# A change to a kernel

A Trainium2 kernel in Tile for eight cores. Each change is traced through the code before it is run; then its result is given, and at the end why.

## The inputs

From the reference program:

~~~python
kernel_name = 'mk_hybrid_d1_jaxref_r8_02353d'
~~~

The reference program's inputs, by name, type and shape, before any split over the cores:

~~~text
L0_attn_a_u: bfloat16 [16, 256, 128]
L0_attn_a_A_log: bfloat16 [64]
L0_attn_a_D: bfloat16 [128]
L0_attn_a_C_re: bfloat16 [128, 64]
L0_attn_a_C_im: bfloat16 [128, 64]
L0_attn_a_log_dt: bfloat16 [128]
L0_attn_b_W_attn: bfloat16 [768, 128]
L0_attn_b_W_proj: bfloat16 [128, 512]
L0_ffn_Wg: bfloat16 [128, 8]
L0_ffn_bg: bfloat16 [8]
L0_ffn_W1: bfloat16 [8, 128, 256]
L0_ffn_b1: bfloat16 [8, 256]
L0_ffn_W2: bfloat16 [8, 256, 128]
L0_ffn_b2: bfloat16 [8, 128]
~~~

## The kernel

This version passes the check below. Parts that the changes do not touch are left out, as marked.

~~~python
import math
import ml_dtypes
import numpy as np
import concourse.bass as bass
import concourse.tile as tile
from concourse import mybir
BF = mybir.dt.bfloat16
F32 = mybir.dt.float32
U32 = mybir.dt.uint32
I32 = mybir.dt.int32
PEAK = 38.0
ACT = mybir.ActivationFunctionType
ALU = mybir.AluOpType
AX = mybir.AxisListType
PE = mybir.EngineType.PE
ENG = mybir.EngineType
bf16 = ml_dtypes.bfloat16
def input_shard_spec():
    return {"L0_attn_a_u": (("core_a", "core_b", "hbm"), None, None)}
def _tables():
    k = np.arange(256)[:, None].astype(np.float64)
    l = np.arange(256)[None, :].astype(np.float64)
    ang = (2 * k + 1) * (2 * l + 1) * np.pi / 1024
    sym = np.stack([np.cos(ang), np.sin(ang)], 0)
    cs = sym.transpose(1, 0, 2).reshape(128, 2, 2, 256)
    th = (2 * k + 1) * l * np.pi / 512
    fk = np.stack([np.cos(th), np.sin(th)], 0) / 256.0
    fk = fk.reshape(2, 128, 2, 256).transpose(3, 0, 2, 1)
    fk = fk.reshape(32, 8, 4, 128).transpose(0, 2, 1, 3).reshape(32, 8 * 512)
    fk = np.tile(fk[None], (4, 1, 1)).reshape(128, 8 * 512)
    p = np.arange(128)
    bm = (p[:, None] // 32 == np.arange(4)[None, :]).astype(np.float64)
# ... lines 33 to 47 stand in the diff
    out = outs[0]
    x_in = ins["L0_attn_a_u"]
    cs_np, fk_np, f32_np, bfc_np = _tables()
    cs_d = nc.inline_tensor(cs_np, name="cs_tab")
    fk_d = nc.inline_tensor(fk_np, name="fk_tab")
    f32_d = nc.inline_tensor(f32_np, name="f32_tab")
    bfc_d = nc.inline_tensor(bfc_np, name="bfc_tab")
    with tc.sbuf_pool(name="const", bufs=1) as cp, tc.sbuf_pool(name="work", bufs=1) as wp:
        alog = cp.tile([128, 1], BF, name="alog")
        for h, q in enumerate((nc.scalar, nc.gpsimd)):
            q.dma_start(alog[64 * h:64 * h + 64, :], ins["L0_attn_a_A_log"][:].unsqueeze(1))
        ldt = cp.tile([128, 128], BF, name="ldt")
        nc.sync.dma_start(ldt[:], ins["L0_attn_a_log_dt"][:].partition_broadcast(128))
        nc.scalar.preload_act_table_set("natural_log_exp_and_others")
        xx = cp.tile([128, 2, 2, 128], BF, name="xx")
        nc.sync.dma_start(xx[:].rearrange("p b c m -> p b (c m)"), x_in.rearrange("b (p c) m -> p b (c m)", c=2))
# ... lines 64 to 81 stand in the diff
        hm = f32c[:, 12:20]
        h16 = f32c[:, 20:36]
        nc.sync.dma_start(fk[:, 0:2], fkv[:, 0:2])
        dbc = cp.tile([128, 128], BF, name="dbc")
        nc.sync.dma_start(dbc[:], ins["L0_attn_a_D"][:].partition_broadcast(128))
        wa = cp.tile([128, 6, 128], BF, name="wa")
        nc.sync.dma_start(wa[:], ins["L0_attn_b_W_attn"].rearrange("(s o) c -> o s c", o=128))
        wpr = cp.tile([128, 4, 128], BF, name="wpr")
        nc.sync.dma_start(wpr[:], ins["L0_attn_b_W_proj"].rearrange("c (s k) -> c s k", s=4))
        wgr = cp.tile([128, 8], BF, name="wgr")
        nc.sync.dma_start(wgr[:], ins["L0_ffn_Wg"][:, :])
        wgb = cp.tile([128, 8], BF, name="wgb")
        nc.sync.dma_start(wgb[:], ins["L0_ffn_Wg"][127, :].partition_broadcast(128))
        wg = cp.tile([128, 2, 8], BF, name="wg")
        nc.gpsimd.memset(wg[:, 1, :], 0.0)
        nc.sync.dma_start(wg[127:128, 0, :], ins["L0_ffn_bg"][:].unsqueeze(0))
        w1r = cp.tile([128, 8, 256], BF, name="w1r")
        nc.sync.dma_start(w1r[0:127], ins["L0_ffn_W1"][:, 0:127, :].rearrange("e d h -> d e h"))
        w1l = cp.tile([128, 8, 256], BF, name="w1l")
        nc.sync.dma_start(w1l[:], ins["L0_ffn_W1"][:, 127, :].partition_broadcast(128))
        w1 = cp.tile([128, 8, 256], BF, name="w1")
        nc.sync.dma_start(w1[127:128], ins["L0_ffn_b1"][:, :].unsqueeze(0))
        w2 = cp.tile([128, 16, 128], BF, name="w2")
        nc.sync.dma_start(w2[:], ins["L0_ffn_W2"].rearrange("e (c p) d -> p (e c) d", p=128))
        b2 = cp.tile([8, 128], BF, name="b2")
        nc.sync.dma_start(b2[:], ins["L0_ffn_b2"][:, :])
        jv = wp.tile([128, 40], F32, name="jv")
        nc.gpsimd.iota(jv[:, 0:32], [[-8, 32]], base=0, channel_multiplier=0, allow_small_or_imprecise_dtypes=True)
        nc.gpsimd.iota(jv[:, 32:40], [[-1, 8]], base=0, channel_multiplier=0, allow_small_or_imprecise_dtypes=True)
        eps = wp.tile([128, 1], F32, name="eps")
        nc.vector.memset(eps[:], 1e-5)
        warm = wp.tile([128, 512], BF, name="warm")
        nc.vector.memset(warm[:], 0.0)
        kd = wp.tile([128, 8, 4, 32], BF, name="kd")
        nc.vector.memset(kd[:, :, :, 16:32], 0.0)
        vmt = [wp.tile([128, 2, 544], BF, name="vm%d" % b) for b in range(2)]
        vzt = [wp.tile([128, 544], BF, name="vz%d" % b) for b in range(2)]
        vm = [t_[:, :, 0:512].rearrange("p t (j x) -> p t j x", j=4) for t_ in vmt]
        vz = [t_[:, 0:512].rearrange("p (j x) -> p j x", j=4) for t_ in vzt]
        xnc = {n: wp.tile([128, 2, 128], BF, name=n + "xn") for n in ("m1a", "m1b", "m2a", "m2b")}
        def ln_bn(src, pfx):
            st = wp.tile([128, 2, 6], F32, name=pfx + "st")
            for t in range(2):
                nc.vector.bn_stats(st[:, t, :], src[:, t, :])
            return st
        def ln_aggr(st, pfx):
            mv = wp.tile([128, 2, 2], F32, name=pfx + "mv")
            for t in range(2):
                nc.vector.bn_aggr(mv[:, t, :], st[:, t, :])
            return mv
        def ln_stats(src, pfx):
            return ln_aggr(ln_bn(src, pfx), pfx)
        def ln_rstd(mv, pfx):
            rs = wp.tile([128, 2], F32, name=pfx + "rs")
            nc.scalar.activation(rs[:], mv[:, :, 1], ACT.Ln, bias=eps[:])
            nc.scalar.activation(rs[:], rs[:], ACT.Exp, scale=-0.5)
            return rs
        mhalf = wp.tile([128, 2], F32, name="mhalf")
        nc.vector.memset(mhalf[:], -0.5)
        def pool_rstd(mv, pfx):
            rs = wp.tile([128, 2], F32, name=pfx + "rs")
            nc.gpsimd.tensor_scalar(rs[:], mv[:, :, 1], 1e-5, None, ALU.add)
            nc.gpsimd.tensor_tensor(rs[:], rs[:], mhalf[:], ALU.pow)
            return rs
        def ln_apply(eng, src, dst, mv, rs, m=128):
            for t in range(2):
                eng.tensor_scalar(dst[:, t, 0:m], src[:, t, 0:m], mv[:, t, 0:1], rs[:, t:t + 1],
                                  ALU.subtract, ALU.mult)
        def layernorm(src, dst, pfx, m=128):
            mv = ln_stats(src, pfx)
# ... lines 152 to 157 stand in the diff
            kf = pk.tile([128, 4, 128], F32, name="kf")
            def heat(n):
                for _ in range(n):
                    nc.tensor.matmul(kf[:].rearrange("p a b -> p (a b)"), lhsT=warm[:, 0:128], rhs=warm[:],
                                     start=True, stop=True)
            heat(8)
            nega = wp.tile([128, 1], F32, name="nega")
            dtg = wp.tile([128, 16, 4], F32, name="dtg")
            for h in range(2):
                ps = slice(64 * h, 64 * h + 64)
                nc.scalar.activation(dtg[ps], ldt[ps, :].rearrange("p (mi g) -> p g mi", mi=4)[:, 16 * h:16 * h + 16, :],
                                     ACT.Exp)
            nc.scalar.activation(nega[:], alog[:], ACT.Exp)
            ar1 = wp.tile([128, 64, 32], F32, name="ar1")
            ar2 = wp.tile([128, 64, 8], F32, name="ar2")
            dtf = dtg[:].rearrange("p g m -> p (g m)").unsqueeze(2)
            e1 = wp.tile([128, 16, 128], BF, name="e1")
            e2 = wp.tile([128, 64, 8], BF, name="e2")
            e2c = wp.tile([128, 16, 4, 8], BF, name="e2c")
            u = wp.tile([128, 2, 2, 128], BF, name="u")
            def ar1_part(eng, q):
                s = slice(16 * q, 16 * q + 16)
                eng.tensor_tensor(ar1[:, s, :], dtf[:, s].to_broadcast([128, 16, 32]),
                                  jv[:, 0:32].unsqueeze(1).to_broadcast([128, 16, 32]), ALU.mult)
            def e1_part(q):
                nc.scalar.activation(e1[:].rearrange("p g x -> p (g x)")[:, 512 * q:512 * q + 512],
                                     ar1[:, 16 * q:16 * q + 16, :].rearrange("p s a -> p (s a)"), ACT.Exp, scale=nega[:])
            ar1_part(nc.vector, 0)
            nc.gpsimd.tensor_tensor(ar2[:], dtf.to_broadcast([128, 64, 8]),
                                    jv[:, 32:40].unsqueeze(1).to_broadcast([128, 64, 8]), ALU.mult)
# ... lines 188 to 192 left out
            nc.scalar.activation(e2[:], ar2[:], ACT.Exp, scale=nega[:])
# ... lines 194 to 196 left out
            nc.tensor.transpose(ct0[:], cdup[:].rearrange("p h n -> p (h n)"), ident)
            heat(8)
            cts = wp.tile([128, 16, 4], BF, name="cts")
            for h in range(2):
                ps = slice(64 * h, 64 * h + 64)
                nc.vector.tensor_copy(cts[ps], ct0[ps, :].rearrange("p (mi g) -> p g mi", mi=4)[:, 16 * h:16 * h + 16, :])
            mvs = [ln_stats(x[b], "l%d" % b) for b in range(2)]
            nc.vector.tensor_tensor(e2c[:].rearrange("p g m b -> p (g m) b"), e2[:],
                                    cts[:].rearrange("p g m -> p (g m)").unsqueeze(2).to_broadcast([128, 64, 8]), ALU.mult)
            rss = [pool_rstd(mvs[b], "l%d" % b) for b in range(2)]
            ln_apply(nc.vector, x[0], u[:, 0], mvs[0], rss[0])
            for tl in xnc.values():
                nc.gpsimd.memset(tl[:, :, 127:128], 1.0)
            for b in range(2):
                for tl in (vmt[b], vzt[b]):
                    nc.gpsimd.memset(tl[:], 0.0)
# ... lines 213 to 220 left out
            for h in range(2):
                ps = slice(64 * h, 64 * h + 64)
                kp = pk.tile([128, 16, 4, 8], F32, name="kp", bufs=2)
                for g in range(16):
                    nc.tensor.matmul(kp[:, g].rearrange("p m b -> p (m b)"), lhsT=e1[ps, g, :],
                                     rhs=e2c[ps, g].rearrange("p m b -> p (m b)"), start=True, stop=True)
                if h == 0:
                    nc.vector.tensor_tensor(kd[:, :, :, 0:16].rearrange("p b m g -> p g m b"), kp[:],
                                            bm.unsqueeze(1).unsqueeze(3).to_broadcast([128, 16, 4, 8]), ALU.mult)
                else:
                    for m in range(4):
                        ps = slice(32 * m, 32 * m + 32)
                        nc.scalar.copy(kd[ps, :, m, 16:32].rearrange("p b g -> p g b"), kp[ps, :, m, :])
# ... lines 234 to 240 left out
            nc.vector.tensor_scalar(dbw[:], dbc[:], 1.0 / 256, None, ALU.mult)
            kfc = [pk.tile([128, 128], F32, name="kp", bufs=2) for _ in range(2)]
            for c in (2, 3, 0, 1):
# ... lines 244 to 247 left out
                if c == 3:
# ... lines 249 to 251 left out
                    nc.vector.tensor_tensor(pa[b][:, 2:4], ub[:, b, 2:4], k1[:, 2:4], ALU.mult)
                    nc.vector.tensor_tensor(pb[b][:, 0:2], ub[:, b, 0:2], k1[:, 2:4], ALU.mult)
# ... lines 254 to 258 left out
            for s in range(6):
                nc.tensor.transpose(wpv[:, 128 * s:128 * s + 128], wa[:, s, :], ident)
            for s in range(4):
                nc.tensor.transpose(wps2[:, s, :], wpr[:, s, :], ident)
            heat(2)
            nc.scalar.copy(wat[:], wpv[:, 0:768].rearrange("p (s c) -> p s c", s=6))
            nc.scalar.copy(wpt[:], wps2[:])
            yps = []
            for b in range(2):
                yp = pk.tile([128, 2, 128], F32, name="yp%d" % b)
                yps.append(yp)
                nc.vector.tensor_tensor(pa[b][:, 0:2], ub[:, b, 0:2], k1[:, 0:2], ALU.mult)
                if b == 0:
                    nc.vector.tensor_tensor(yy[b][:, 0:2], pa[b][:, 0:2], pa[b][:, 2:4], ALU.subtract)
                nc.vector.tensor_tensor(pb[b][:, 2:4], ub[:, b, 2:4], k1[:, 0:2], ALU.mult)
                if b == 0:
                    nc.vector.tensor_tensor(yy[b][:, 2:4], pb[b][:, 0:2], pb[b][:, 2:4], ALU.add)
                if b:
                    heat(3)
                    nc.vector.tensor_tensor(pa[b][:, 2:4], ub[:, b, 2:4], k1[:, 2:4], ALU.mult)
                    nc.vector.tensor_tensor(x1[0][:], x[0], yps[0][:], ALU.add)
                    mva = ln_stats(x1[0], "m1a")
                    nc.vector.tensor_tensor(pb[b][:, 0:2], ub[:, b, 0:2], k1[:, 2:4], ALU.mult)
                    nc.vector.tensor_tensor(yy[b][:, 0:2], pa[b][:, 0:2], pa[b][:, 2:4], ALU.subtract)
                    nc.vector.tensor_tensor(yy[b][:, 2:4], pb[b][:, 0:2], pb[b][:, 2:4], ALU.add)
                for lc in range(2):
                    for c in range(4):
                        nc.tensor.matmul(yp[:, lc], lhsT=cs[:, c % 2, c // 2, lc::2], rhs=yy[b][:, c],
                                         start=(c == 0), stop=(c == 3))
            nc.gpsimd.tensor_tensor(wgd[0:127], wgr[0:127], wgb[0:127], ALU.subtract)
            nc.gpsimd.tensor_copy(wg[0:127, 0, :], wgd[0:127])
# ... lines 290 to 295 stand in the diff
        x2 = [wp.tile([128, 2, 128], F32, name="x2_%d" % b) for b in range(2)]
        x3 = [wp.tile([128, 2, 128], F32, name="x3_%d" % b) for b in range(2)]
        scale = 1.0 / math.sqrt(8.0)
        with tc.psum_pool(name="ps", bufs=1, reuse_waits="tile") as pp, tc.manual_schedule(engines={PE}):
            def bank(name, shape=(128, 512), dt=F32, tag="a"):
                return pp.tile(list(shape), dt, tag=tag, name=name, bufs=2 if tag == "a" else 1)
            def big(name, shape):
                return pp.tile(list(shape), F32, tag="st", name=name, bufs=2)
            def heat2(n):
                hb = big("heat", (128, 2, 512))
                for i in range(n):
                    nc.tensor.matmul(hb[:, i % 2], lhsT=warm[:, 0:128], rhs=warm[:], start=True, stop=True)
            def ln_transpose(src, pfx, bg, xn=None, mv=None, split=False, hot=0):
                m = 128 if xn is None else 127
# ... lines 310 to 316 stand in the diff
                    yield
                if bg:
                    yield
                ln_apply(nc.vector, src, xn, mv, rs, m)
                if bg:
                    yield
                xt = wp.tile([128, 256], BF, name=pfx + "xt")
                tp = bank(pfx + "tp", (128, 2, 128), BF)
                for t in range(2):
                    nc.tensor.transpose(tp[:, t, :], xn[:, t, :], ident)
                if pfx in ("m1a", "m2b"):
                    heat2(2)
                dst = xt[:].rearrange("p (m t) -> p t m", t=2)
                if bg:
                    nc.vector.tensor_copy(dst, tp[:])
                else:
                    nc.scalar.copy(dst, tp[:])
                yield
                return xt
            def moe(xs, xo, pfx, bg, alt=False):
                xt = yield from ln_transpose(xs, pfx, bg, xnc[pfx], mva if pfx == "m1a" else None,
                                            hot=7 if pfx == "m2b" else 0)
                hs, ts, ys = {}, {}, {}
                sm = bank(pfx + "sm", (128, 2, 8), tag="a" if bg or alt else "v1")
# ... lines 341 to 343 left out
                def hidden(g, half=None):
                    if half is None:
                        hp = big(pfx + "hp", (128, 2, 2, 256))
                        h = wp.tile([128, 2, 2, 256], BF, name="h", bufs=4)
# ... lines 348 to 358 left out
                    if half == 0:
                        hs[g] = wp.tile([128, 2, 2, 256], BF, name="h", bufs=4)
                    hp = bank(pfx + "hp", (128, 2, 256))
# ... lines 362 to 365 left out
                def outp(g):
                    y = bank(pfx + "y", (128, 2, 2, 128))
                    h = hs.pop(g)
# ... lines 369 to 374 left out
                def scale_y(g):
                    tm = wp.tile([128, 4, 128], BF, name="tm", bufs=6)
                    nc.vector.tensor_tensor(tm[:], ys.pop(g)[:].rearrange("p i t m -> p (i t) m"),
                                            comb[:, 2 * g:2 * g + 2, :].rearrange("p e t -> p (e t)").unsqueeze(2)
                                            .to_broadcast([128, 4, 128]), ALU.mult)
# ... lines 380 to 386 left out
                if not bg:
                    nc.scalar.activation(ed[:], ed[:], ACT.Exp)
# ... lines 389 to 393 left out
                nc.vector.tensor_tensor(oh[:].rearrange("p t i e -> p (t i) e"),
                                        io8.unsqueeze(1).to_broadcast([128, 4, 8]),
                                        ixf[:].rearrange("p t i -> p (t i)").unsqueeze(2).to_broadcast([128, 4, 8]),
                                        ALU.is_equal)
                if bg:
# ... lines 399 to 402 left out
                    nc.scalar.activation(ed[:], ed[:], ACT.Exp)
# ... lines 404 to 408 left out
                sp = wp.tile([128, 2], F32, name=pfx + "sp")
                nc.vector.tensor_scalar(sp[:], ed[:], 1.0, None, ALU.add)
                w01 = wp.tile([128, 2], F32, name=pfx + "w01")
                nc.vector.reciprocal(w01[:], sp[:])
                tw = wp.tile([128, 2, 8], F32, name=pfx + "tw")
                for t in range(2):
                    nc.vector.scalar_tensor_tensor(tw[:, t], oh[:, t, 1], ed[:, t:t + 1], oh[:, t, 0], ALU.mult, ALU.add)
                comb = wp.tile([128, 8, 2], F32, name=pfx + "comb")
                nc.vector.tensor_tensor(comb[:].rearrange("p e t -> p t e"), tw[:],
                                        w01[:].unsqueeze(2).to_broadcast([128, 2, 8]), ALU.mult)
                cbb = wp.tile([128, 2, 8], BF, name=pfx + "cbb")
                nc.vector.tensor_copy(cbb[:], comb[:].rearrange("p e t -> p t e"))
                def comb_t():
                    ctp = bank(pfx + "ctp", (8, 2, 128), BF, tag="a" if bg or alt else "v1")
                    for t in range(2):
                        nc.tensor.transpose(ctp[:, t, :], cbb[:, t, :], ident)
# ... lines 425 to 427 left out
                def acc_b2():
                    for t in range(2):
                        nc.tensor.matmul(acc[:, t], lhsT=cbt[:, t, :], rhs=b2[:], start=(t == 0), stop=False,
                                         skip_group_check=True)
                def acc_g(g):
                    for i in range(2):
                        nc.tensor.matmul(acc[:].rearrange("p t m -> p (t m)"), lhsT=ident,
                                         rhs=ts[g][:, 2 * i:2 * i + 2].rearrange("p t m -> p (t m)"),
                                         start=False, stop=(g == 3 and i == 1), skip_group_check=True)
                if bg:
# ... lines 438 to 450 left out
                else:
# ... lines 452 to 468 left out
                    acc = bank(pfx + "acc", (128, 2, 128), tag="a" if alt else "v0")
# ... lines 470 to 474 left out
                    yield
                    if not alt:
                        outp(3)
                        scale_y(3)
                    acc_g(1)
                    acc_g(2)
                    yield
                    acc_g(3)
                if bg:
                    acc = bank(pfx + "acc", (128, 2, 128))
                    acc_b2()
                    for g in range(4):
                        acc_g(g)
                nc.vector.tensor_tensor(xo[:], xs[:], acc[:], ALU.add)
                yield
            xta = {}
            kbs = {}
# ... lines 492 to 497 stand in the diff
                xta[b] = xt
                qt[b] = wp.tile([128, 4, 256], BF, name="qt%d" % b)
                kt[b] = wp.tile([128, 8, 256], BF, name="kt%d" % b)
                kb = kbs[b] = wp.tile([128, 256], BF, name="kb%d" % b)
                kp = bank("kps", (128, 256), tag="a" if bg else "v0")
                nc.tensor.matmul(kp[:], lhsT=wat[:, 4, :], rhs=xt[:], start=True, stop=True)
                def q_mm(sp):
                    qp = bank("qps", (128, 2, 256))
                    for s in range(2):
                        nc.tensor.matmul(qp[:, s], lhsT=wat[:, 2 * sp + s, :], rhs=xt[:], start=True, stop=True)
                    return qp
                if bg:
                    nc.vector.tensor_copy(kb[:], kp[:])
                    nc.vector.tensor_copy(qt[b][:, 0:2], q_mm(0)[:])
                    for i in (0, 4):
                        nc.vector.tensor_scalar(kt[b][:, i, :], kb[:], hm[:, i:i + 1], None, ALU.mult)
                    yield
                    nc.vector.tensor_copy(qt[b][:, 2:4], q_mm(1)[:])
                    yield
                else:
                    qps = [q_mm(sp) for sp in range(2)]
                    nc.scalar.copy(qt[b][:, 0:2], qps[0][:])
                    for i in (0, 4):
                        nc.vector.tensor_scalar(kt[b][:, i, :], kp[:], hm[:, i:i + 1], None, ALU.mult)
                    nc.scalar.copy(kb[:], kp[:])
                    yield
                    nc.vector.tensor_copy(qt[b][:, 2:4], qps[1][:])
                for i in (1, 5):
                    nc.vector.tensor_scalar(kt[b][:, i, :], kb[:], hm[:, i:i + 1], None, ALU.mult)
                yield
                xz = wp.tile([128, 2, 64], BF, name="xz%d" % b)
                nc.vector.tensor_copy(xz[:], xt[:].rearrange("p (c h m) -> p c h m", c=2, h=2)[:, :, 0, :])
                vp = bank("vps", (128, 3, 128))
# ... lines 531 to 539 stand in the diff
                    nc.vector.tensor_copy(diag(vmt[b][:, t]), heads(vp[:, t]))
# ... lines 541 to 577 stand in the diff
                vt = [wp.tile([128, 2, 128], BF, name="vt%d" % b) for b in range(2)]
                ob = [wp.tile([128, 2, 512], BF, name="ob%d" % b) for b in range(2)]
                for b in range(2):
                    vp = bank("sv", (128, 2, 128))
                    for t in range(2):
                        nc.tensor.matmul(vp[:, t], lhsT=xta[b][:, 128 * t:128 * t + 128], rhs=wat[:, 5, :],
                                         start=True, stop=True)
                    nc.vector.tensor_copy(vt[b][:], vp[:])
                with tc.For_i(0, 16, 1) as h:
                    for b in range(2):
                        km = wp.tile([128, 256], BF, name="km", bufs=2)
                        nc.vector.tensor_scalar(km[:], kbs[b][:], h16[:, bass.ds(h, 1)], None, ALU.mult)
                        with tc.For_i(0, 4, 1) as g:
                            for t in range(2):
                                sp_ = bank("ss", (128, 256))
                                nc.tensor.matmul(sp_[:], lhsT=qt[b][:, bass.ds(g, 1), t::2].rearrange("p a q -> p (a q)"),
                                                 rhs=km[:], start=True, stop=True)
                                sm = wp.tile([128, 256], F32, name="ssm", bufs=2)
# ... lines 596 to 598 left out
                                nm = wp.tile([128, 4], F32, name="snm", bufs=2)
                                nc.vector.tensor_reduce(nm[:, 0:1], sm[:], AX.X, ALU.max)
                                nc.vector.tensor_scalar(nm[:, 1:2], nm[:, 0:1], -scale, None, ALU.mult)
                                pe_ = wp.tile([128, 256], BF, name="spe", bufs=2)
                                nc.scalar.activation(pe_[:], sm[:], ACT.Exp, scale=scale, bias=nm[:, 1:2],
                                                     accum_out=nm[:, 2:3])
                                nc.vector.reciprocal(nm[:, 3:4], nm[:, 2:3])
                                tp = bank("stp", (128, 2, 128), BF)
                                for i in range(2):
                                    nc.tensor.transpose(tp[:, i], pe_[:, 128 * i:128 * i + 128], ident)
                                ptt = wp.tile([128, 2, 128], BF, name="sptt", bufs=2)
                                nc.vector.tensor_copy(ptt[:], tp[:])
                                po = bank("spo", (128, 8))
                                for i in range(2):
                                    nc.tensor.matmul(po[:], lhsT=ptt[:, i], rhs=vt[b][:, i, bass.ds(h * 8, 8)],
                                                     start=(i == 0), stop=(i == 1))
                                nc.vector.tensor_scalar(ob[b][:, t, bass.ds(g * 128 + h * 8, 8)], po[:], nm[:, 3:4], None,
                                                        ALU.mult)
                with tc.For_i(0, 4, 1) as g:
                    for b in range(2):
                        for t in range(2):
                            tp = bank("sot", (128, 128), BF)
                            nc.tensor.transpose(tp[:], ob[b][:, t, bass.ds(g * 128, 128)], ident)
                            ot = wp.tile([128, 128], BF, name="sot_", bufs=2)
                            nc.vector.tensor_copy(ot[:], tp[:])
                            pj = bank("spj", (128, 128))
                            nc.tensor.matmul(pj[:], lhsT=ot[:], rhs=wpt[:, bass.ds(g, 1), :].rearrange("p a c -> p (a c)"),
                                             start=True, stop=True)
# ... lines 627 to 634 stand in the diff
            def scores(b, sp, j, pi):
                q2 = qt[b][:, 2 * sp:2 * sp + 2, :]
                if True:
                    cr = [(ci, slice(64 * ci, 64 * ci + 64), dict(skip_group_check=True, tile_position=(64 * ci, 0)))
                          for ci in range(2)]
                    if j < 4:
                        st = big("st", (128, 2, 2, 256))
                        for ci, r, kw in cr:
                            nc.tensor.matmul(st[:, ci, :, 64:256], lhsT=kt[b][r, 4 * pi + j, 0:128],
                                             rhs=q2[r, :, 64:256], start=True, stop=True, **kw)
# ... lines 645 to 651 stand in the diff
                            for ci, r, kw in cr:
                                nc.tensor.matmul(st[64 * z:64 * z + 64, ci], lhsT=ident[r, r],
                                                 rhs=mz[r].unsqueeze(1).to_broadcast([64, 8, 64]), start=True, stop=False,
                                                 skip_group_check=True, tile_position=(64 * ci, 64 * z))
                        for jj in range(4):
                            for z in range(2):
                                for ci, r, kw in cr:
                                    nc.tensor.matmul(st[64 * z:64 * z + 64, ci, jj],
# ... lines 660 to 666 stand in the diff
                        pm = pt[:, :, :, 0:128].rearrange("p c s (h q) -> p (c s) h q", h=2)
# ... lines 668 to 720 stand in the diff
                            yield None
                            pend.append((b, sp, j, (p0, scores(b, sp, j, 1))))
                            flight[:] = [pt for e in pend for pt in e[3]]
                            yield b, sp, j
                while pend:
                    pvs(*pend.pop(0))
            def proj(b):
# ... lines 728 to 735 stand in the diff
                with tc.collective(replica_groups=[list(range(8))], shared_outs=[every[b][:]], sems=1) as cc:
                    (recv,) = cc.sems
                    cc.remote_dma_broadcast_einops(every[b][:], mine[b][:].rearrange("p t m -> p (t m)"), remote_sem=recv,
                                                   repeat="R p f -> S p R f")
                    cc.wait_inc(recv, 16, acquire=[every[b][:]])
                nc.sync.dma_start(out.rearrange("(r b) (p c) m -> b p r (c m)", b=2, c=2)[b], every[b][:])
                yield
            def chain(*gs):
                for g in gs:
                    yield from g
            def run(g, n=10 ** 9):
                for _ in range(n):
                    try:
                        next(g)
# ... lines 750 to 758 stand in the diff
            mA, mB = moe(x1[0], x2[0], "m1a", False), moe(x1[1], x2[1], "m1b", False, True)
            pA = prep(0, False)
            for g, n in ((mA, 2), (mB, 1), (mA, 6), (mB, 1), (mA, 1), (mB, 1),
                         (pA, 1), (mB, 1), (pA, 1), (mB, 1), (pA, 2)):
                run(g, n)
            done = []
            def mark(g):
                yield from g
                done.append(1)
            bg1 = chain(pA, mB, mark(prep(1, True)), guard(0), guard(1), verdict())
            bg2 = chain(pause(1), proj(0), moe(x3[0], mine[0], "m2a", True), send(0))
# ... lines 770 to 776 stand in the diff
                    ok = nc.values_load(flag[0:1, 0:1], min_val=0, max_val=1)
                    with tc.If(ok == 0, preferred_fallthrough_block=False):
                        exact_attention(list(flight))
                    bg = bg2
            run(proj(1))
            mB = moe(x3[1], mine[1], "m2b", False)
            run(bg2)
            run(chain(mB, send(1)))
~~~

## The check

Each version is built for the chip and then run in the instruction-level simulator with its race detector on. The run must end, and the outputs must be finite and agree with the reference within bounds. A version can fail by a data race, a semaphore race, a deadlock, NaN or inf, wrong values, a read of memory that it has not written, or a refusal by the build. The simulator fills memory that was never written with NaN and refuses most reads of bytes that still belong to an earlier tile. Tile gives a tile its slot at its first write; tiles of one tag take their slots in the order in which the code first writes them, while other ready work may be reordered; a deadlock over slots is found when the kernel is built.

## Change 1, to the kernel above

~~~diff
--- before.py
+++ after.py
@@ -33,15 +33,16 @@
     io8 = np.broadcast_to(np.arange(8.0)[None], (128, 8))
     hm = ((p[:, None] // 8) % 8 == np.arange(8)[None, :]).astype(np.float64)
     h16 = (p[:, None] // 8 == np.arange(16)[None, :]).astype(np.float64)
-    f32 = np.concatenate([bm, io8, hm, h16], 1).astype(np.float32)
+    low = (p[:, None] % 32 < 16).astype(np.float64)
+    f32 = np.concatenate([bm, io8, hm, h16, low, 1 - low], 1).astype(np.float32)
     ident = np.eye(128)
     q = np.arange(64)
     triq = np.where(q[None, :] >= (p[:, None] % 64), 0.0, -30000.0)
-    om = np.zeros((128, 4, 32))
-    for j in range(4):
-        om[:, j, 8 * j:8 * j + 8] = 1
     blk = (p[:, None] // 8 == p[None, :] // 8).astype(np.float64)
-    bfc = np.concatenate([ident, triq, om.reshape(128, 128), blk], 1).astype(bf16)
+    low = (p % 32 < 16).astype(np.float64)
+    px = (p[:, None] == p[None, :] + 16) * low[None, :]
+    py = (p[:, None] == p[None, :] - 16) * (1 - low)[None, :]
+    bfc = np.concatenate([ident, triq, px, py, blk], 1).astype(bf16)
     return cs.reshape(128, 1024).astype(bf16), fk.astype(bf16), f32, bfc
 def kernel(tc: tile.TileContext, ins: dict, outs: list) -> None:
     nc = tc.nc
@@ -64,18 +65,18 @@
         x = [xx[:, b] for b in range(2)]
         cdup = cp.tile([128, 2, 64], BF, name="cdup")
         nc.scalar.dma_start(cdup[:], ins["L0_attn_a_C_re"][:, :].unsqueeze(1).to_broadcast([128, 2, 64]))
-        bfc = cp.tile([128, 448], BF, name="bfc")
+        bfc = cp.tile([128, 576], BF, name="bfc")
         nc.sync.dma_start(bfc[:], bfc_d[:, :])
         ident = bfc[:, 0:128]
         mz = bfc[:, 128:192]
-        om = bfc[:, 192:320].rearrange("p (j c) -> p j c", j=4)
-        blk = bfc[:, 320:448]
+        perm = (bfc[:, 192:320], bfc[:, 320:448])
+        blk = bfc[:, 448:576]
         cs = cp.tile([128, 2, 2, 256], BF, name="cs")
         nc.scalar.dma_start(cs[:], cs_d[:, :].rearrange("p (l c k) -> p l c k", l=2, c=2))
         fk = cp.tile([128, 4, 8, 128], BF, name="fk")
         fkv = fk_d[:, :].rearrange("p (c b k) -> p c b k", b=8, c=4)
         nc.sync.dma_start(fk[:, 2:4], fkv[:, 2:4])
-        f32c = cp.tile([128, 36], F32, name="f32c")
+        f32c = cp.tile([128, 38], F32, name="f32c")
         nc.scalar.dma_start(f32c[:], f32_d[:, :])
         bm = f32c[:, 0:4]
         io8 = f32c[:, 4:12]
@@ -152,6 +153,7 @@
             ln_apply(nc.vector, src, dst, mv, ln_rstd(mv, pfx), m)
         k1 = wp.tile([128, 4, 128], BF, name="k1")
         x1 = [wp.tile([128, 2, 128], F32, name="x1_%d" % b) for b in range(2)]
+        wpz = wp.tile([128, 2, 4, 128], BF, name="wpz")
         wat = wp.tile([128, 6, 128], BF, name="wat")
         wpt = wp.tile([128, 4, 128], BF, name="wpt")
         with tc.psum_pool(name="ps_k", bufs=1) as pk, tc.manual_schedule(engines={PE, ENG.DVE, ENG.Activation, ENG.Pool}):
@@ -290,6 +292,13 @@
             nc.gpsimd.tensor_tensor(wg[0:127, 1, :], wgd[0:127], wg[0:127, 0, :], ALU.subtract)
             for e in range(0, 8, 2):
                 nc.gpsimd.tensor_tensor(w1[0:127, e:e + 2], w1r[0:127, e:e + 2], w1l[0:127, e:e + 2], ALU.subtract)
+            for i in range(2):
+                nc.gpsimd.tensor_scalar(wpz[:, i], wpt[:], f32c[:, 36 + i:37 + i], None, ALU.mult)
+            for b in range(2):
+                for tl in (vmt[b][:, 0], vmt[b][:, 1], vzt[b][:]):
+                    for lo in (16, 256):
+                        nc.gpsimd.memset(tl[:, lo:lo + 272].rearrange("p (j y) -> p j y", j=2)[:, :, 0:128].rearrange(
+                            "p j (c e) -> p j c e", c=4)[:, :, :, 0:8], 1.0)
             nc.vector.tensor_tensor(x1[1][:], x[1], yps[1][:], ALU.add)
         every = [wp.tile([128, 8, 256], BF, name="every%d" % b) for b in range(2)]
         mine = [wp.tile([128, 2, 128], BF, name="mine%d" % b) for b in range(2)]
@@ -310,7 +319,7 @@
                 if xn is None:
                     xn = wp.tile([128, 2, 128], BF, name=pfx + "xn")
                 mv = mv or ln_stats(src, pfx)
-                rs = pool_rstd(mv, pfx) if bg else ln_rstd(mv, pfx)
+                rs = pool_rstd(mv, pfx) if bg or pfx == "at0" else ln_rstd(mv, pfx)
                 if hot:
                     heat2(hot)
                 if split:
@@ -492,6 +501,9 @@
             qt = {}
             kt = {}
             ctm = {}
+            def diag(ap):
+                return ap.rearrange("p (j y) -> p j y", j=4)[:, :, 0:128].rearrange(
+                    "p j (c e) -> p j c e", c=4)[:, :, :, 0:8]
             def prep(b, bg):
                 pfx = "at%d" % b
                 xt = yield from ln_transpose(x2[b], pfx, bg, split=not bg)
@@ -531,9 +543,6 @@
                 for t in range(2):
                     nc.tensor.matmul(vp[:, t, :], lhsT=xt[:, 128 * t:128 * t + 128], rhs=wat[:, 5, :], start=True, stop=True)
                 nc.tensor.matmul(vp[:, 2, :], lhsT=xz[:].rearrange("p c m -> p (c m)"), rhs=wat[:, 5, :], start=True, stop=True)
-                def diag(ap):
-                    return ap.rearrange("p (j y) -> p j y", j=4)[:, :, 0:128].rearrange(
-                        "p j (c e) -> p j c e", c=4)[:, :, :, 0:8]
                 def heads(ap):
                     return ap.rearrange("p (c j d) -> p j c d", c=4, j=4)
                 for t in range(2):
@@ -541,37 +550,25 @@
                 nc.vector.tensor_copy(diag(vzt[b][:]), heads(vp[:, 2]))
                 for i in (2, 6, 3, 7):
                     nc.vector.tensor_scalar(kt[b][:, i, :], kb[:], hm[:, i:i + 1], None, ALU.mult)
-                ctm[b] = wp.tile([128, 4, 256], BF, name="ctm%d" % b)
-                yield
-            mx = wp.tile([128, 2, 3], F32, name="mx")
+                ctm[b] = wp.tile([128, 2, 4, 256], BF, name="ctm%d" % b)
+                yield
+            mx = wp.tile([128, 2, 2], F32, name="mx")
             def guard(b):
-                sq = wp.tile([128, 5, 256], BF, name="sq%d" % b)
-                nc.gpsimd.tensor_tensor(sq[:, 4], kbs[b][:], kbs[b][:], ALU.mult)
-                for g in range(2):
-                    nc.gpsimd.tensor_tensor(sq[:, 2 * g:2 * g + 2], qt[b][:, 2 * g:2 * g + 2], qt[b][:, 2 * g:2 * g + 2],
-                                            ALU.mult)
-                yield
-                yield
-                yield
-                for g, n in ((2, 1), (0, 2), (1, 2)):
-                    nq = bank("nq", (128, 512))
-                    nc.tensor.matmul(nq[:, 0:256 * n], lhsT=blk, rhs=sq[:, 2 * g:2 * g + n].rearrange("p s q -> p (s q)"),
-                                     start=True, stop=True)
-                    nc.vector.tensor_reduce(mx[:, b, g:g + 1], nq[:, 0:256 * n], AX.X, ALU.max)
-                    yield
+                nc.vector.tensor_reduce(mx[:, b, 0:1], qt[b][:], AX.XY, ALU.max, apply_absolute_value=True)
+                yield
+                nc.vector.tensor_reduce(mx[:, b, 1:2], kbs[b][:], AX.X, ALU.max, apply_absolute_value=True)
+                yield
             flag = wp.tile([1, 1], I32, name="flag")
             def verdict():
-                bq = wp.tile([128, 2], F32, name="bq")
                 bd = wp.tile([128, 2], BF, name="bd")
-                nc.vector.tensor_tensor(bq[:], mx[:, :, 0], mx[:, :, 1], ALU.max)
-                nc.vector.tensor_tensor(bd[:], bq[:], mx[:, :, 2], ALU.mult)
+                nc.vector.tensor_tensor(bd[:], mx[:, :, 0], mx[:, :, 1], ALU.mult)
                 yield
                 bt = bank("bt", (1, 2, 128))
                 for b in range(2):
-                    nc.tensor.matmul(bt[:, b], lhsT=bd[:, b:b + 1], rhs=ident, start=True, stop=True)
+                    nc.tensor.matmul(bt[:, b], lhsT=bd[:, b:b + 1], rhs=blk, start=True, stop=True)
                 pk_ = wp.tile([1, 1], F32, name="pk_")
                 nc.vector.tensor_reduce(pk_[:], bt[:].rearrange("p b n -> p (b n)"), AX.X, ALU.max)
-                nc.vector.tensor_scalar(pk_[:], pk_[:], (PEAK / scale) ** 2, None, ALU.is_le)
+                nc.vector.tensor_scalar(pk_[:], pk_[:], PEAK / scale, None, ALU.is_le)
                 nc.vector.tensor_copy(flag[:], pk_[:])
                 yield
             def exact_attention(pending):
@@ -627,8 +624,9 @@
                             nc.vector.tensor_tensor(x2[b][:, t], x2[b][:, t], pj[:], ALU.add)
                 nc.vector.memset(ctm[0][:], 0.0)
                 nc.vector.memset(qt[1][:], 0.0)
-                nc.vector.memset(vmt[1][:], 0.0)
-                nc.vector.memset(vzt[1][:], 0.0)
+                for t in range(2):
+                    nc.vector.memset(diag(vmt[1][:, t]), 0.0)
+                nc.vector.memset(diag(vzt[1][:]), 0.0)
                 for pt in pending:
                     nc.gpsimd.memset(pt[:], 1.0)
             oacc = {}
@@ -645,7 +643,7 @@
                         for ci, r, kw in cr:
                             nc.tensor.matmul(st[:, ci, :, 0:64], lhsT=kt[b][r, 4 * pi + j, 128:256],
                                              rhs=q2[r, :, 192:256], start=True, stop=True, **kw)
-                        pt = wp.tile([128, 2, 2, 256], BF, name="pt", bufs=8)
+                        pt = wp.tile([128, 2, 2, 256], BF, name="pt", bufs=10)
                     else:
                         st = big("stz", (128, 2, 4, 2, 64))
                         for z in range(2):
@@ -660,7 +658,7 @@
                                                      lhsT=kt[b][r, 4 * pi + jj, 128 * z:128 * z + 64],
                                                      rhs=q2[r, :, 128 * z:128 * z + 64], start=False, stop=(jj == 3),
                                                      skip_group_check=True, tile_position=(64 * ci, 64 * z))
-                        pt = wp.tile([128, 2, 4, 2, 64], BF, name="pt", bufs=8)
+                        pt = wp.tile([128, 2, 4, 2, 64], BF, name="pt", bufs=10)
                     sl = "p a b c -> p (a b c)" if j < 4 else "p a b c d -> p (a b c d)"
                     nc.scalar.activation(pt[:].rearrange(sl), st[:].rearrange(sl), ACT.Exp, scale=scale)
                     if j < 4:
@@ -668,53 +666,62 @@
                         nc.gpsimd.affine_select(pm, pm, [[0, 4], [0, 2], [1, 64]], ALU.is_ge, 0.0, base=64,
                                                 channel_multiplier=-1)
                     return pt
+            late = {}
             def pvs(b, sp, j, pts):
-                first = j == (0, 4)[sp]
-                last = j == (4, 3)[sp]
-                if first:
-                    oacc[b, sp] = [pp.tile([128, 2, 2, 128], F32, name="v%d" % t) for t in range(2)]
+                if j == 0:
+                    oacc[b, sp] = [pp.tile([128, 2, 256], F32, name="v%d" % t) for t in range(2)]
                 bk = oacc[b, sp]
-                def mm(t, kind, ks, kk, c, q, rhs, start, stop):
+                def mm(i, ks, kk, c, q, rhs, start, stop):
                     o = slice(32 * c, 32 * c + 32)
-                    lhs = (kk[ks, o], om[ks, j if j < 4 else jj, :])[kind]
-                    nc.tensor.matmul(bk[t][o, kind, :, q], lhsT=lhs, rhs=rhs, start=start, stop=stop,
+                    nc.tensor.matmul(bk[i][o, :, q], lhsT=kk[ks, o], rhs=rhs, start=start, stop=stop,
                                      skip_group_check=True, tile_position=(ks.start, 32 * c))
                 full = slice(0, 128)
-                hi = slice(64, 128)
+                def second(j, pts):
+                    for c in range(4):
+                        mm(j // 2, full, vm[b][:, 1, j], c, slice(192, 256), pts[c % 2][:, c // 2, :, 0:64], False, j == 3)
+                def zpart(h):
+                    for u in range(2):
+                        for c in range(4):
+                            for z in range(2):
+                                i = (h + z) % 2
+                                ks = slice(64 * z, 64 * z + 64)
+                                mm(i, ks, vz[b][:, 2 * i + u], c, slice(128 * z, 128 * z + 64),
+                                   pts[c % 2][ks, c // 2, 2 * i + u], h == 0 and i == 1 and u == 0, i == 0 and h == 1 and u == 1)
                 if j < 4:
-                    for kind in range(2):
-                        for c in range(4):
-                            mm(0, kind, full, vm[b][:, 0, j], c, hi, pts[c % 2][:, c // 2, :, 64:128],
-                               first and kind == 0, False)
-                    for kind in range(2):
-                        for c in range(4):
-                            mm(1, kind, full, vm[b][:, 0, j], c, full, pts[c % 2][:, c // 2, :, 128:256],
-                               first and kind == 0, False)
-                    for kind in range(2):
-                        for c in range(4):
-                            mm(1, kind, full, vm[b][:, 1, j], c, hi, pts[c % 2][:, c // 2, :, 0:64], False, last)
+                    for c in range(4):
+                        mm(j // 2, full, vm[b][:, 0, j], c, slice(64, 256), pts[c % 2][:, c // 2, :, 64:256], j == 0, False)
+                    if j == 1:
+                        late[0] = pts
+                    else:
+                        second(j, pts)
                 else:
-                    for jj in range(4):
-                        for kind in range(2):
-                            for c in range(4):
-                                for z in range(2):
-                                    ks = slice(64 * z, 64 * z + 64)
-                                    mm(z, kind, ks, vz[b][:, jj], c, slice(0, 64), pts[c % 2][ks, c // 2, jj],
-                                       first and jj == 0 and kind == 0, last and jj == 3)
-                if last:
-                    rc = wp.tile([128, 2, 2, 128], F32, name="rc", bufs=2)
-                    for t in range(2):
-                        nc.scalar.activation(rc[:, t], bk[t][:, 1], ACT.Ln)
-                    for t in range(2):
-                        nc.scalar.activation(rc[:, t], rc[:, t], ACT.Exp, scale=-1.0)
-                        nc.vector.tensor_tensor(ctm[b][:, 2 * sp:2 * sp + 2, 128 * t:128 * t + 128], bk[t][:, 0], rc[:, t],
-                                                ALU.mult)
+                    zpart(0)
+                    second(1, late.pop(0))
+                    zpart(1)
+                if j in (4, 3):
+                    i = int(j == 3)
+                    if i == 0:
+                        late[1] = [wp.tile([128, 2, 256], BF, name="ob", bufs=4) for _ in range(2)]
+                    ob = late[1]
+                    nc.vector.tensor_copy(ob[i][:], bk[i][:])
+                    if i:
+                        sums = bank("sums", (128, 2, 256))
+                        for k in range(2):
+                            nc.tensor.matmul(sums[:].rearrange("p s q -> p (s q)"), lhsT=perm[k],
+                                             rhs=ob[k][:].rearrange("p s q -> p (s q)"), start=(k == 0), stop=(k == 1))
+                        rc = wp.tile([128, 2, 256], F32, name="rc", bufs=2)
+                        rb = wp.tile([128, 2, 256], BF, name="rb", bufs=2)
+                        nc.scalar.activation(rc[:], sums[:], ACT.Ln)
+                        nc.scalar.activation(rb[:], rc[:], ACT.Exp, scale=-1.0)
+                        for k in range(2):
+                            (nc.gpsimd if (b, sp) != (1, 1) else nc.vector).tensor_tensor(
+                                ctm[b][:, k, 2 * sp:2 * sp + 2], ob[k][:], rb[:], ALU.mult)
             flight = []
             def attention(bs, lag):
                 pend = []
                 for b in bs:
                     for sp in range(2):
-                        for j in ((0, 1, 2, 3, 4), (4, 0, 1, 2, 3))[sp]:
+                        for j in (0, 1, 4, 2, 3):
                             p0 = scores(b, sp, j, 0)
                             if len(pend) >= lag:
                                 pvs(*pend.pop(0))
@@ -728,8 +735,9 @@
                 op = bank("op", (128, 2, 128))
                 for t in range(2):
                     for s in range(4):
-                        nc.tensor.matmul(op[:, t, :], lhsT=ctm[b][:, s, t::2], rhs=wpt[:, s, :],
-                                         start=(s == 0), stop=(s == 3))
+                        for k in range(2):
+                            nc.tensor.matmul(op[:, t, :], lhsT=ctm[b][:, k, s, t::2], rhs=wpz[:, k, s, :],
+                                             start=(s == 0 and k == 0), stop=(s == 3 and k == 1))
                 nc.vector.tensor_tensor(x3[b][:], x2[b][:], op[:], ALU.add)
                 yield
             def send(b):
@@ -750,9 +758,6 @@
                     except StopIteration:
                         return False
                 return True
-            def pause(n):
-                for _ in range(n):
-                    yield
             def pause(n):
                 for _ in range(n):
                     yield
@@ -770,7 +775,7 @@
             bg = bg1
             for at in attention((0, 1), 2):
                 run(bg, 1)
-                while at == (0, 1, 3) and not done:
+                while at == (0, 1, 2) and not done:
                     run(bg1, 1)
                 if at == (1, 0, 1):
                     run(bg1)
~~~

### Trace

1. The hunks in order.
 - Tables: `f32` gains `low` and `1 - low`. `om` leaves `bfc`, and `px`, `py` enter.
 - Tile `bfc` becomes 576 wide and `f32c` 38 wide. `perm` and `blk` are re-sliced.
 - New tile `wpz`. It is filled on Pool, and ones are written into `vmt`, `vzt`.
 - `pool_rstd` is used for "at0". `diag` is hoisted.
 - `ctm` doubles, `mx` shrinks, and `guard` and `verdict` are rewritten without `nq` banks.
 - The fallback clears only the diagonals.
 - `pt` goes from 8 to 10 slots.
 - `pvs` is rewritten: banks `v0`/`v1`, a new "sums" in tag a, and tiles `ob`, `rc`, `rb`. The order of j becomes 0,1,4,2,3.
 - `proj` uses `wpz`. The duplicate `pause` is dropped. The drain condition becomes (0,1,2).

2. Widths. f32: 4+8+8+16+1+1 = 38, so columns 36 and 37 are the two masks, as `f32c[:, 36 + i:37 + i]` reads. bfc: 128+64+128+128+128 = 576. Slices 192:320, 320:448 and 448:576 are px, py and blk. No remaining printed line uses `om`.

3. Do the ones collide with V? `diag` puts V at 136j+32c+e with e<8. In the 128-wide view that is x = 32c+8j+e.
 - lo=16: ones at 16+32c for j=0 (x=16+32c), and at 152+32c for j=1 (x=24+32c).
 - lo=256: j=2 has x=32c, and 392+32c for j=3 has x=8+32c.
 - V of j=2 and 3 lies at x=16+32c and 24+32c.
 No byte is shared. The slices end at 288 and 528, inside 544. The remaining columns come from `nc.gpsimd.memset(tl[:], 0.0)`, earlier on Pool in the manually ordered block and on the same partitions, so no Q7 core reads or writes another core's rows.

4. Do the permutations match? Bank 0 (heads 0,1) holds values in rows 0..15 of each 32 and sums in 16..31. Bank 1 (heads 2,3) is reversed. `px` gives out row m<16 the row m+16 of ob[0]. `py` gives a high row m the row m-16 of ob[1]. Row 0 gets ob[0] row 16, and row 24 (head 3) gets ob[1] row 8, head 3's ones. All 128 rows of `sums` are positive sums, so Ln is finite. Useless rows hold sum times reciprocal, finite, and `wpz` multiplies them by zero. `wpz[:, 0]` keeps p%32<16, the rows of k=0.

5. Accumulation bits, by hand.
 - j=0: four full-row matmuls (c=0..3) to bank 0, columns 64:256, start True. Each clears only its own 32-row quadrant.
 - j=1: adds, and `late[0] = pts`.
 - j=4, `zpart(0)`, u=0: z=0 goes to bank 0 columns 0:64 without start. The bits are clear, so it overwrites. z=1 goes to bank 1 columns 128:192 with start True. u=1 adds.
 - `second(1, ...)` adds to bank 0 columns 192:256.
 - `zpart(1)`: z=0 goes to bank 1 columns 0:64, bits clear. z=1 goes to bank 0 columns 128:192 and adds, with stop at u=1.
 - j=2: bank 1 columns 64:256 without start. Columns 128:192 add and the others overwrite. The Trainium skill's PSUM page states this per column and quadrant.
 - j=3: the last is `second`, with stop True.
 Every head meets first keys, second keys and both z blocks exactly once.

6. Row tiles: the same page calls two row tiles in one bank and quadrant a collision. In one zpart, i = (h+z)%2, so z=0 and z=1 hit different banks. Across the two zparts, bank 1 quadrant c goes from row tile 64 to row tile 0, and bank 0 goes the other way. Between them stands `second(1)`, whose matmul c uses all rows of column tile c. It shares array rows with both sides, so the two tiles never run together. The same question for z=0 of zpart(1) before j=2: that one is followed by full-row matmuls too.

7. Shapes. Output `[32, 2, 192]` against `pts[...][:, c // 2, :, 64:256]` is `[128, 2, 192]`. The z operand is `[64, 2, 64]`. `[128, 2, 256]` F32 is 2048 bytes, one bank. Tag a 2, st 4, v0 and v1 2: eight banks as before.

8. Does "sums" in tag a deadlock? It is first written inside `pvs`, at yields of the background generators. A cycle needs both tag a banks held by tiles whose next needed access is a later PE instruction. The printed prep, verdict and guard code reads its banks before yielding, or with DVE copies that need no later PE work. `acc` of m1b (alt) holds one bank over two yields, which leaves the other. Lines 343 to 474 are partly left out, and nothing printed there holds a second one. The sums matmul itself waits for copies whose inputs come earlier on PE.

9. Slots. pt: while j=3's first tile is scored, tiles of 1, 4, 2 and one of 3 are live, 7 of 10. Then pvs(4) frees four. `ob`: four slots, two per (b, sp), released by the multiply into `ctm`. ob[0] is first written at j=4 and ob[1] at j=3, in tag order.

10. Bank 0 is read by DVE at j=4. j=2 and 3 write only `j // 2` = 1, another bank.

11. Who writes `ctm` before `proj`? Each (b, sp) writes both k and slots 2sp:2sp+2. At (1,0,1) the pending list is (1,0,0),(1,0,1), so (0,1,3) has been issued and ctm[0] is whole before bg2. prep(1) is forced complete at (0,1,2), two steps ahead of scores(1,0,0). `late[0]` is empty at the fallback.

12. Guard: `bd` is max|q|·max|k| per dimension, and blk sums over 8 rows, so it bounds |q·k| against PEAK/scale, about 107. It is looser than the norm product. If it trips, the fallback runs: ctm[0] is zero, the V diagonals are zero, the ones remain, so the sums stay positive and valid rows are 0. Both `mx` columns are written for both b. The outputs are F32. `bt` has two groups in one bank, each a single matmul, so the second start loses nothing.

13. Operands on Pool: `wpz`, `ctm`, `ob`, `rb` and `pool_rstd` are all SBUF. `sums` is read by ACT. The (1,1) multiply on DVE is SBUF too. Exp and Ln share the preloaded set.

14. Space: pt +4 KiB, ctm +4, ob +4, rb +2, wpz +2, sq −5, about 11 KiB net. The full total cannot be formed from the printed lines.

15. Precision: sums, reciprocal and product are rounded to bf16, about 0.4% each on the attention branch only.

16. Weighing. No certain fault was found. The riskiest new access is `zpart(1)` writing each bank from the other row tile, closed by `second(1, late.pop(0))` between the zparts. Residual risks are the tag a banks in the unseen moe lines, and bf16 rounding. The forecast is a pass.

Verdict before the run: it passes the check (chance of passing: 82 in 100).

### Result

The version failed with a data race.

~~~text
concourse.bass_interp.WorkerRaceCondition: Worker process crashed during simulation: 1 (exit code 1), 2 (exit code 1), 3 (exit code 1), 4 (exit code 1), 5 (exit code 1), 6 (exit code 1), 7 (exit code 1), 8 (exit code 1)
Worker 1 raised bass_rust.PsumBankConflict: PSUM bank conflict (core 0): PE WRITE(v1_807) and the earlier PE WRITE(v1_807) both use PSUM bank 6, partitions 0-31, and nothing orders them: the earlier instruction is PE instruction #724 and engine PE is only synchronized with PE instructions through #676. PSUM collision: two Tensor Engine matmuls from different row tiles (stationary operands at SBUF partitions 64 and 0, tiling mode 64x32) write the same PSUM bank quadrant (partitions 0-31 and 0-31) without ordering. The PE array runs different row tiles of one tiling mode concurrently; on trn2 th [cut]
Prior Instruction I-898 :  PE Matmult out=[dt.float32@v1_807_set+128:[[512, 32], [256, 2], [1, 64]]] in=[dt.bfloat16@pt_804_set+65920:[[1024, 64], [1, 128]], dt.bfloat16@vz0_153_set+35200:[[544, 64], [1, 32]]] start_tensor_calc=False stop_tensor_calc=False tile_size=(64, 32) tile_position=(64, 0) ldweights=False  layer=timed_kernel
Current Instruction I-909 :  PE Matmult out=[dt.float32@v1_807_set:[[512, 32], [256, 2], [1, 64]]] in=[dt.bfloat16@pt_804_set+256:[[1024, 64], [1, 128]], dt.bfloat16@vz0_153_set+256:[[544, 64], [1, 32]]] start_tensor_calc=False stop_tensor_calc=False tile_size=(64, 32) tile_position=(0, 0) ldweights=False  layer=timed_kernel
Prior Instruction Traceback:
File "kernel.py", line 776, in kernel
for at in attention((0, 1), 2):
File "kernel.py", line 727, in attention
pvs(*pend.pop(0))
File "kernel.py", line 698, in pvs
zpart(0)
File "kernel.py", line 688, in zpart
~~~

## Trying a fix

The message names two TensorE writes to `v1_807`, bank 6, partitions 0-31, in mode 64x32. Prior I-898, PE instruction #724, is `zpart(0)`, z=1, c=0: row tile 64, offset 128. Current I-909 is `zpart(1)`, z=0: row tile 0, offset 0. PE is synchronized only through #676; the explanation is cut after "on trn2 th". The line `i = (h + z) % 2` gives each bank both row tiles; the old code kept row tile 64z in bank z. Step 6 trusted the full-row matmul of `second(1, late.pop(0))`, which supplies no ordering wait. Bank 0 has the mirrored slip. A repair can use a wait or an explicit drain, separate banks for the two row tiles, or one row tile for all writes. Full-height operands, with the other z's rows of `vz` zero, cover both banks without a stall or another PSUM bank.

~~~diff
--- before.py
+++ after.py
@@ -117,7 +117,7 @@
         nc.vector.memset(kd[:, :, :, 16:32], 0.0)
         vmt = [wp.tile([128, 2, 544], BF, name="vm%d" % b) for b in range(2)]
-        vzt = [wp.tile([128, 544], BF, name="vz%d" % b) for b in range(2)]
+        vzt = [wp.tile([128, 2, 544], BF, name="vz%d" % b) for b in range(2)]
         vm = [t_[:, :, 0:512].rearrange("p t (j x) -> p t j x", j=4) for t_ in vmt]
-        vz = [t_[:, 0:512].rearrange("p (j x) -> p j x", j=4) for t_ in vzt]
+        vz = [t_[:, :, 0:512].rearrange("p t (j x) -> p t j x", j=4) for t_ in vzt]
         xnc = {n: wp.tile([128, 2, 128], BF, name=n + "xn") for n in ("m1a", "m1b", "m2a", "m2b")}
         def ln_bn(src, pfx):
@@ -296,7 +296,8 @@
                 nc.gpsimd.tensor_scalar(wpz[:, i], wpt[:], f32c[:, 36 + i:37 + i], None, ALU.mult)
             for b in range(2):
-                for tl in (vmt[b][:, 0], vmt[b][:, 1], vzt[b][:]):
+                for eng, tl in ((nc.gpsimd, vmt[b][:, 0]), (nc.gpsimd, vmt[b][:, 1]),
+                                (nc.vector, vzt[b][0:64, 0]), (nc.vector, vzt[b][64:128, 1])):
                     for lo in (16, 256):
-                        nc.gpsimd.memset(tl[:, lo:lo + 272].rearrange("p (j y) -> p j y", j=2)[:, :, 0:128].rearrange(
+                        eng.memset(tl[:, lo:lo + 272].rearrange("p (j y) -> p j y", j=2)[:, :, 0:128].rearrange(
                             "p j (c e) -> p j c e", c=4)[:, :, :, 0:8], 1.0)
             nc.vector.tensor_tensor(x1[1][:], x[1], yps[1][:], ALU.add)
@@ -548,5 +549,7 @@
                 for t in range(2):
                     nc.vector.tensor_copy(diag(vmt[b][:, t]), heads(vp[:, t]))
-                nc.vector.tensor_copy(diag(vzt[b][:]), heads(vp[:, 2]))
+                for z in range(2):
+                    r = slice(64 * z, 64 * z + 64)
+                    nc.vector.tensor_copy(diag(vzt[b][r, z]), heads(vp[r, 2]))
                 for i in (2, 6, 3, 7):
                     nc.vector.tensor_scalar(kt[b][:, i, :], kb[:], hm[:, i:i + 1], None, ALU.mult)
@@ -627,5 +630,5 @@
                 for t in range(2):
                     nc.vector.memset(diag(vmt[1][:, t]), 0.0)
-                nc.vector.memset(diag(vzt[1][:]), 0.0)
+                    nc.vector.memset(diag(vzt[1][:, t]), 0.0)
                 for pt in pending:
                     nc.gpsimd.memset(pt[:], 1.0)
@@ -685,7 +688,6 @@
                             for z in range(2):
                                 i = (h + z) % 2
-                                ks = slice(64 * z, 64 * z + 64)
-                                mm(i, ks, vz[b][:, 2 * i + u], c, slice(128 * z, 128 * z + 64),
-                                   pts[c % 2][ks, c // 2, 2 * i + u], h == 0 and i == 1 and u == 0, i == 0 and h == 1 and u == 1)
+                                mm(i, full, vz[b][:, z, 2 * i + u], c, slice(128 * z, 128 * z + 64),
+                                   pts[c % 2][:, c // 2, 2 * i + u], h == 0 and i == 1 and u == 0, i == 0 and h == 1 and u == 1)
                 if j < 4:
                     for c in range(4):
~~~

Every accumulating matmul in `pvs` now has row position 0 and height 128, so no bank meets two row tiles. The zero rows of `vz` remove the other block's terms exactly, since the `pt` values are finite; start flags and columns stay. The two wider tiles add 2176 bytes per partition in all, with an unknown total. The half-row ones go to DVE, avoiding a shifted core mapping on Pool. A later fault hidden by this one is the main risk. Chance of passing: 80 in 100.

The patched version passed the check.

The run confirms that full-height operands, with the other block's rows of `vz` at zero, pass the check; the patched version was not run on a chip. The patch cures the fault: no bank written in `pvs` now meets two row tiles. It gives up the possible overlap of the two z blocks' half-height matmuls. "without a stall" is unproven: nothing was timed. Moving the half-row ones to DVE was not tested alone.

## Why change 1 failed

The rule that decides the case is on the Trainium skill's PSUM page: different row tiles may not access one bank at the same time, and software must synchronize them. Before the change, `mm(z, kind, ks, ...)` chose the bank by z, so each bank saw only one half-height row tile.

True overlap on a chip is a real collision. Whether the intervening full-row matmuls would prevent that overlap was not run on a chip and stays unclear.

The trace in hindsight. Step 6 found the exact place and closed it wrongly. It said that a full-row matmul "shares array rows with both sides, so the two tiles never run together". That is an inference about occupancy of the array, and no cited rule makes it an ordering. The printed code gives only PE program order between the `zpart` calls, and `second(1, ...)` writes `j // 2` = 0, so it does not even touch the bank `v1`. Comparing the removed `mm(z, kind, ks, ...)` with `i = (h + z) % 2` showed that the former separation of row tiles by bank was gone. Step 16 then named this as the riskiest access and still relied on the same unsupported closure.

Step 12 also errs in calling the new guard looser than the norm product. Up to the bf16 rounding of `bd` it still bounds |q·k|, but the two bounds are not ordered: if q and k lie along different dimensions, the new one is zero and the norm product positive.

To carry over. When a change lets matmuls from different row tiles of one tiling mode (here, stationary rows from 0 and from 64 in mode 64x32) write the same PSUM bank quadrant, look for an explicit ordering between them, separate banks, or a single row tile for all of them. A full-row matmul issued in between did not count as ordering in this check.
